# A change to a kernel

A Trainium2 kernel in raw Bass. Each change is traced through the code before it is run; then its result is given, and at the end why.

## The inputs

From the reference program:

~~~python
kernel_name = 'mk_perceiver_d2_seqx_r4_1e10bf'
~~~

The reference program's inputs, by name, type and shape:

~~~text
x: float32 [8, 64, 256]
ctx_1024: float32 [8, 1601, 256]
L0_xattn_Wq: float32 [256, 256]
L0_xattn_Wk: float32 [256, 256]
L0_xattn_Wv: float32 [256, 256]
L0_xattn_Wo: float32 [256, 256]
L0_attn_Wq: float32 [256, 256]
L0_attn_Wk: float32 [256, 256]
L0_attn_Wv: float32 [256, 256]
L0_attn_Wo: float32 [256, 256]
L0_attn_bo: float32 [256]
L0_ffn_Wg: float32 [256, 256]
L0_ffn_bg: float32 [256]
L0_ffn_We: float32 [8, 256, 256]
L0_ffn_be: float32 [8, 256]
L1_xattn_Wq: float32 [256, 256]
L1_xattn_bq: float32 [256]
L1_xattn_Wk: float32 [256, 256]
L1_xattn_bk: float32 [256]
L1_xattn_Wv: float32 [256, 256]
L1_xattn_bv: float32 [256]
L1_xattn_Wo: float32 [256, 256]
L1_xattn_bo: float32 [256]
L1_attn_A: float32 [64, 64]
L1_attn_B: float32 [64, 256]
L1_attn_C: float32 [256, 64]
L1_attn_gamma: float32 [256]
L1_attn_beta: float32 [256]
L1_ffn_router_gate: float32 [8, 256]
L1_ffn_w_gate: float32 [8, 1024, 256]
L1_ffn_router_up: float32 [8, 256]
L1_ffn_w_up: float32 [8, 1024, 256]
L1_ffn_router_down: float32 [8, 1024]
L1_ffn_w_down: float32 [8, 256, 1024]
~~~

## The kernel

This version passes the check below. Parts that the changes do not touch are left out, as marked.

~~~python
from contextlib import ExitStack
import concourse.bass as bass
import numpy as np
from concourse import mybir
F32 = mybir.dt.float32
F16 = mybir.dt.float16
U32 = mybir.dt.uint32
ALU = mybir.AluOpType
ACT = mybir.ActivationFunctionType
AX = mybir.AxisListType
P = 128
D = 256
KC = D // P
B = 8
G = 2 * B
NQ = 64
T = B * NQ
TT = T // P
H = 16
DH = D // H
NP = H // 2
S = 1601
KT = -(-S // P)
HALF = (S + 1) // 2
E = 8
FI = 1024
# ... lines 27 to 33 stand in the diff
M_SCALE = 64.0
LN_EPS = 1e-5
F32_MAX = 3.4028234663852886e38
CLAMP = 1e6
HALVES = [(0, HALF), (HALF, S - HALF)]
TILE_ROWS = [min(P, S - P * k) for k in range(KT)]
QUARTERS = [(0, HALF - HALF // 2), (HALF - HALF // 2, HALF // 2), (HALF, HALF // 2), (HALF + HALF // 2, HALF // 2)]
QW = QUARTERS[0][1]
V_TILES = [range(2 * v, min(2 * v + 2, KT)) for v in range((KT + 1) // 2)]
K_UNITS, V_UNITS = 8, len(V_TILES)
PROLOGUE_UNITS = ("Q K0 K1 P0 P1 K2 P2 K3 P3 V0 P4 P5 K4 P6 P7 K5 P8 K6 P9 V1 P10 K7 P11 N0 P12 N1 P13 N2 P14 P15 "
                  "T N3").split()
# ... lines 46 to 64 left out
PRING = 4
# ... lines 66 to 79 left out
def events(g, k):
    at = KT * g + k
# ... lines 82 to 127 left out
def users_before():
    before, last = {}, {3: ("q32_done", 1)}
    for name in PROLOGUE_UNITS:
        if name == "Q":
            continue
        r, at = (1 if name[0] == "N" else 0), place(name, True)
        before[name, r] = last.get(at)
        last[at] = read_by(name, r)
    before["q_turn", 0, 0], before["q_make", 0, 0] = None, event_read_by("q_turn", 0, 0)
    for g in range(G):
        for k in range(KT):
            for name in STEP_UNITS[k]:
                if name in ("S", "W") or not has_unit(name, g):
                    continue
                r, at = round_of(name, g), 3 if name == "O" else place(name, False)
                before[name, r] = last.get(at)
                last[at] = read_by(name, r)
# ... lines 145 to 149 left out
    last[3] = read_by("O", G - 1)
    for event in LAST:
        if event_read_by(*event):
            before[event] = last[3]
            last[3] = event_read_by(*event)
# ... lines 155 to 161 stand in the diff
    return max([m for m in range(n) if ctx_slot(m) == ctx_slot(n)], default=None)
def ctx_loads(n):
    return sum(ctx_slot(m) == ctx_slot(n) for m in range(n + 1))
def build(nc, d, out):
    with ExitStack() as ctx:
        def sb(stack, name, shape, dt=F32):
            return stack.enter_context(nc.sbuf_tensor(name, shape, dt))
        sems = {}
        def sem(name):
            if name not in sems:
                sems[name] = ctx.enter_context(nc.semaphore(name))
            return sems[name]
        def need(eng, name, value):
            if value > 0:
                eng.wait_ge(sem(name), value)
# ... lines 177 to 186 left out
        small = sb(ctx, "small", [P, 24])
# ... lines 188 to 197 left out
        topi = sb(ctx, "topi", [P, 3 * TT, 8], U32)
        topf = sb(ctx, "topf", [P, 3 * TT, 2])
        pr = sb(ctx, "pr", [P, 3 * TT, 2])
# ... lines 201 to 207 stand in the diff
        ones16 = sb(ctx, "ones16", [P, P], F16)
        xn = sb(ctx, "xn", [P, D])
        xnT = sb(ctx, "xnT", [P, KC, P])
        xh = sb(ctx, "xh", [P, KC, P], F16)
        xl = sb(ctx, "xl", [P, KC, P], F16)
# ... lines 213 to 226 left out
        with ExitStack() as s:
            st_s = sb(s, "st_s", [N, 2, NQ])
# ... lines 229 to 232 left out
            g_f = sb(s, "g_f", [P, D], U32)
        with ExitStack() as s:
            stage0 = sb(s, "stage0", [P, KC * 2 * D])
# ... lines 236 to 243 stand in the diff
        a_w = sb(ctx, "a_w", [P, D])
        a_wT = sb(ctx, "a_wT", [P, KC, P])
        a_z = sb(ctx, "a_z", [P, D])
# ... lines 247 to 268 left out
        ks = [sb(ctx, "ks0", [P, NP, S], F16)]
        with ExitStack() as s:
# ... lines 271 to 273 left out
            ih = sb(s, "ih", [P, IT, T], F16)
            il = sb(s, "il", [P, IT, T], F16)
            i32 = sb(s, "i32", [P, 2, T])
            sg = sb(s, "sg", [P, 3, T])
            ldT = sb(s, "ldT", [E, T])
        ks.append(sb(ctx, "ks1", [P, NP, S], F16))
        c32 = [c32a[:, 0, :], c32a[:, 1, :], c32b[:, 0, :], c32b[:, 1, :]]
        ch = [sb(ctx, f"ch{i}", [P, KC, S], F16) for i in range(2)]
        cl = [sb(ctx, f"cl{i}", [P, KC, S], F16) for i in range(2)]
        kh = sb(ctx, "kh", [P, 2, S], F16)
        kl = sb(ctx, "kl", [P, 2, S], F16)
# ... lines 285 to 292 stand in the diff
        rinv = sb(ctx, "rinv", [P, GROUPS, NQ])
        osum = sb(ctx, "osum", [P, GROUPS, NQ])
        ps = ctx.enter_context(nc.psum_tensor("ps", [P, 8, BANK], F32))
        flat = ps[:, :, :].rearrange("p b c -> p (b c)")
        slot = [flat[:, 2048:2560], flat[:, 2560:3072], flat[:, 3072:4096], flat[:, 1024:2048]]
        mid = ps[:, 3, :]
        pvb = ps[:, 2, 0:GROUPS * NQ].rearrange("p (g q) -> p g q", g=GROUPS)
        block = ctx.enter_context(nc.Block())
        def heads_by_dim(q):
            return q.rearrange("p (a c) -> p c a", a=H).unsqueeze(3).broadcast_to([P, DH, H, 4])
        @block.sync
        def _(sp):
            def load(dst, src, name):
                sp.dma_start(dst, src).then_inc(sem(name), 16)
            def load_ctx(n):
                b, (k0, w), kc = n // 4, HALVES[n % 4 // 2], n % 2
                if ctx_last(n) is not None:
                    sp.wait_ge(sem("clo_done"), ctx_last(n) + 1)
                load(c32[ctx_slot(n)][:, 0:w], d["ctxT"][b, :, kc, k0:k0 + w], f"ctx_in{ctx_slot(n)}")
            def load_stage(z):
                need(sp, "stage_lo", z - 1)
                if z < 2:
                    src = d["wkv"][z].rearrange("p k w c -> p (k w c)")
                elif z < 6:
                    src = d["fw"][:, (z - 2) // 2, 1024 * (z % 2):1024 * (z % 2) + 1024]
                if z < 6:
                    load(stage[z % 2][:, :], src, f"stage_in{z % 2}")
                else:
                    row = d["fb"][:, 1024 * (z % 2):1024 * (z % 2) + 1024]
                    load(stage[z % 2][64:65, :], row, f"stage_in{z % 2}")
                    load(stage[z % 2][96:97, :], row, f"stage_in{z % 2}")
            def restack(r, mt):
# ... lines 325 to 352 stand in the diff
                    load(d["cparts"][b, part], c[b % 2][:, :, :], f"parts_stored{b % 2}")
            def load_parts(r, h):
                u, b, (k0, w) = r % 2, r - B, HALVES[h]
                sp.wait_ge(sem(f"parts_stored{b % 2}"), 32 * (b // 2 + 1))
                sp.wait_ge(sem(f"parts_stored{u}"), 32 * (B // 2))
                sp.wait_ge(sem("v_mm"), V_UNITS * (r - 2) + (4 if h == 0 else V_UNITS))
                need(sp, f"parts_in{h}", 32 * b)
                for part, c in enumerate((ch, cl)):
                    load(c[u][:, :, k0:k0 + w], d["cparts"][b, part, :, :, k0:k0 + w], f"parts_in{h}")
            def event(name, layer, t):
                if name == "q_store":
                    store_queries(layer, t)
                elif name == "a_v":
                    sp.wait_ge(sem("a_v"), t + 1)
                    for n in range(2):
                        load(d["scratch"][2 * t + n].rearrange("h s c -> s h c"),
                             a_v[NQ * n:NQ * n + NQ, :].rearrange("s (h c) -> s h c", h=H), "scratch_out")
                elif name == "a_qk":
                    sp.wait_ge(sem("scratch_out"), 32 * (t + 1))
                    load(a_w[:, :], d["scratch"].rearrange("b h (q s) c -> (b h q) (s c)", q=4)[P * t:P * t + P, :],
                         "a_w_in")
            load(x[:, :, :], d["x"], "x_in")
# ... lines 375 to 382 stand in the diff
            load_high_queries(1)
            load_queries(1)
            restack(0, 1)
# ... lines 386 to 389 left out
            sp.wait_ge(sem("clo_done"), 8)
            load_stage(1)
            load_stage(2)
            load(wg[:, :, :], d["wg"], "wg_in")
            for g in range(G):
                for k in range(KT):
# ... lines 396 to 415 left out
                    if (g, k) == (2, 0):
                        sp.wait_ge(sem("stage_lo"), STAGE_JOBS)
                        load(aw[:, :, :, :], d["aw"], "aw_in")
                        sp.wait_ge(sem("q_mm"), TT)
                        load(wq[:, :, :], d["wq"][1], "wq1_in")
                    if (g, k) == (B, 8):
                        sp.wait_ge(sem("xo_mm"), TT)
                        load(wo[:, :, :], d["wo"][1], "wo1_in")
                    if (g, k) == (B + 3, 0):
                        sp.wait_ge(sem("f_m"), TT)
                        load(rows[:, 0:2, :], d["rows"][:, 4:6, :], "gamma_in")
                    if (g, k) == (G - 1, 1):
                        sp.wait_ge(sem("main_mm"), 2 * KT * (G - 1))
                        for w in range(3):
                            load(w32[:, w, :], d["wgu"][w], f"w_in{w}")
            for w in range(3, 2 * IT):
                sp.wait_ge(sem("wlo_done"), w - 2)
                load(w32[:, w % 3, :], d["wgu"][w], f"w_in{w % 3}")
            for e in range(E):
                w = 2 * IT + e
                sp.wait_ge(sem("wlo_done"), w - 2)
                load(w32[:, w % 3, :], d["wd"][e], f"w_in{w % 3}")
            sp.wait_ge(sem("x_final"), 1)
            load(out, x[:, :, :], "out_done")
            sp.wait_ge(sem("out_done"), 16)
        @block.gpsimd
        def _(pool):
            def load(dst, src, name):
                pool.dma_start(dst, src).then_inc(sem(name), 16)
# ... lines 445 to 447 left out
            def klo(r, ku):
                mt, (k0, w) = ku // 4, QUARTERS[ku % 4]
                pool.wait_ge(sem("khi_done"), K_UNITS * r + ku + 1)
                nc.gpsimd.tensor_tensor(kl[:, mt, k0:k0 + w], k32[:, ku % 2, 0:w], kh[:, mt, k0:k0 + w],
                                        ALU.subtract).then_inc(sem("klo_done"), 1)
            def event(name, layer, t):
                if name == "q_stats":
                    inverse_root(t)
                elif name in ("out", "a_x", "f_end", "g_stats", "m_stats"):
                    to = {"out": "s_" if layer else "a_", "a_x": "f_", "f_end": "q_", "g_stats": "g_",
# ... lines 458 to 463 stand in the diff
            load(sel[:, :], d["sel"], "const_in")
            load(wo[:, :, :], d["wo"][0], "wo0_in")
            load(am[:, 0, :, :], d["am"], "am_in")
            load(bT[:, :, :], d["bT"], "ssm_in")
            load(cT[:, :], d["cT"], "ssm_in")
            load(rw[:, :, :, :], d["rw"], "rw_in")
            load(rdw[:, :, :], d["rdw"], "rw_in")
            pool.wait_ge(sem("half_ready"), 1)
            inverse_root(0)
            nc.gpsimd.memset(v[:, :, :, DH:VW], 1.0).then_inc(sem("v_ones"), 1)
# ... lines 474 to 491 left out
        def _(pe):
            def mm(o, lhsT, rhs, start, stop, shared=False):
                return nc.tensor.matmul(o, lhsT, rhs, start=start, stop=stop, skip_group_check=shared)
# ... lines 495 to 497 left out
            def input_ready(r, h):
                if r < B:
                    pe.wait_ge(sem("clo_done"), 4 * r + 2 * h + 2)
                else:
                    for h_ in range(h + 1):
                        pe.wait_ge(sem(f"parts_in{h_}"), 32 * (r - B + 1))
# ... lines 504 to 513 left out
            def v_unit(r, vu, o):
                layer, u = r // B, r % 2
                input_ready(r, int(P * (V_TILES[vu][-1] + 1) > HALF))
                for i, kt in enumerate(V_TILES[vu]):
                    n = TILE_ROWS[kt]
                    for kc in range(KC):
                        for m, (c, w) in enumerate(((ch, wvh), (ch, wvl), (cl, wvh))):
                            last = mm(o[0:n, D * i:D * i + D], c[u][:, kc, P * kt:P * kt + n], w[layer][:, kc, :],
                                      kc == 0 and m == 0, kc == KC - 1 and m == 2)
                last.then_inc(sem("v_mm"), 1)
            def p_unit(r, i, o):
                j0, quarter = pairs_and_quarter(i)
                k0, w = QUARTERS[quarter]
                mt = j0 // 4
                if i == 0 and r == 0:
                    pe.wait_ge(sem("qbcur_first"), 1)
                elif i == 0:
# ... lines 531 to 538 stand in the diff
                    pe.wait_ge(sem("const_ready"), 1)
                pe.wait_ge(sem("m_ready"), r + 1)
                for j in range(NP):
                    last = mm(o[0:1, P * j:P * j + P], m16[:, j:j + 1], ident16[:, :], True, True)
                last.then_inc(sem("t_mm"), 1)
            def o_unit(r):
                pe.wait_ge(sem("o_copied"), r + 1)
                mm(mid[:, 0:GROUPS * NQ], sel[:, :], osum[:, :, :].rearrange("p g q -> p (g q)"), True,
                   True).then_inc(sem("o_mm"), 1)
            def run_unit(name, r, prologue=False):
# ... lines 549 to 557 left out
                elif letter == "T":
                    t_unit(r, o)
                else:
                    o_unit(r)
# ... lines 562 to 578 stand in the diff
                    need(pe, "o_copied", g)
                if k % 2 == 0:
                    pe.wait_ge(sem("v_done"), V_UNITS * g + k // 2 + 1)
                pe.wait_ge(sem("exp_done"), 2 * KT * g + 2 * k + 2)
# ... lines 583 to 589 stand in the diff
                for kc in range(KC):
                    last = mm(o, lhsT[kc], rhs[kc], kc == 0, kc == KC - 1)
                return last
            def event(name, layer, t):
# ... lines 594 to 597 left out
                if name.endswith("_turn"):
                    pe.wait_ge(sem("xn_ready"), turn_index(name, layer, t) + 1)
                    src = xm[:, t, :] if name[0] == "m" else xn[:, :]
# ... lines 601 to 603 left out
                elif name == "out":
                    if t == 0:
                        pe.wait_ge(sem(f"wo{layer}_in"), 16)
                    pe.wait_ge(sem("oT_done"), 2 * (B * layer + 2 * t + 2))
# ... lines 608 to 616 left out
                elif name == "power":
# ... lines 618 to 622 left out
                    mm(mid[0:N, N:2 * N], am[:, t, 0, :], am[:, t, 1, :], True, True).then_inc(sem("am_mm"), 1)
# ... lines 624 to 645 left out
                elif name == "a_x":
                    mm(mid[:, D:2 * D], a_m[:, :], a_z[:, :], True, True).then_inc(sem("a_x_mm"), 1)
# ... lines 648 to 683 left out
            pe.wait_ge(sem("ones_in"), 32)
# ... lines 685 to 764 left out
        def _(act):
            def split_stage(z):
                act.wait_ge(sem(f"stage_in{z % 2}"), 16 * (z // 2 + 1) if z < 6 else 16 * 5)
                s = stage[z % 2]
                if z < 2:
                    w = s[:, :].rearrange("p (k w c) -> p k w c", k=KC, w=2)
                    nc.scalar.activation(wkh[z][:, :, :], w[:, :, 0, :], ACT.Copy, scale=W_SCALE)
                    ins = nc.scalar.activation(wvh[z][:, :, :], w[:, :, 1, :], ACT.Copy, scale=W_SCALE)
                elif z < 6:
                    ins = nc.scalar.activation(fwh[:, (z - 2) // 2, 1024 * (z % 2):1024 * (z % 2) + 1024], s[:, :],
                                               ACT.Copy, scale=W_SCALE)
                else:
                    act.wait_ge(sem("fb_clear"), 1)
                    for r in (slice(64, 65), slice(96, 97)):
                        ins = nc.scalar.activation(fb[r, 1024 * (z % 2):1024 * (z % 2) + 1024], s[r, :], ACT.Copy,
                                                   scale=W_SCALE)
                ins.then_inc(sem("stage_hi"), 1)
            def split_ctx(n):
                g, i, s = n // 4, n % 4, ctx_slot(n)
                h, kc, u = i // 2, i % 2, g % 2
                k0, w = HALVES[h]
# ... lines 786 to 788 left out
                nc.scalar.activation(ch[u][:, kc, k0:k0 + w], c32[s][:, 0:w], ACT.Copy).then_inc(sem("chi_done"), 1)
            def after_unit(name, r, prologue=False):
                letter, i, layer = name[0], int(name[1:] or 0), r // B
                o = None if letter == "O" else slot[place(name, prologue)]
                if letter in "KN":
# ... lines 794 to 799 left out
                    if layer:
                        func, how["bias"] = ACT.Identity, bias[:, 1, mt:mt + 1]
                    nc.scalar.activation(k32[:, i % 2, 0:w], o[:, 0:w], func, **how).then_inc(sem("k32_done"), 1)
                    nc.scalar.activation(kh[:, mt, k0:k0 + w], o[:, 0:w], func, **how).then_inc(sem("khi_done"), 1)
                elif letter == "V" and layer == 0:
# ... lines 805 to 807 left out
                    need(act, "pv_mm", KT * (r - 1) + kts[-1] + 1)
                    nc.scalar.activation(v[0:n, kts[0]:kts[-1] + 1, :, 0:DH],
                                         o[0:n, 0:D * len(kts)].rearrange("p (k h d) -> p k h d", h=H, d=DH),
                                         ACT.Copy, scale=1 / W_SCALE).then_inc(sem("v_done"), 1)
# ... lines 812 to 826 stand in the diff
                if w == 2 * IT or w == 2 * IT + 1:
                    act.wait_ge(sem("gu_mm"), w - 1)
                elif w > 2 * IT:
# ... lines 830 to 832 left out
                nc.scalar.activation(wh[:, w % 2, :], w32[:, w % 3, :], ACT.Copy, scale=W_SCALE)\
                   .then_inc(sem("whi_done"), 1)
            def event(name, layer, t):
                if name.endswith("_turn"):
# ... lines 837 to 840 left out
                    if name == "f_turn":
                        act.wait_ge(sem("xnT_ready"), m + 1)
                        nc.scalar.activation(xh[:, :, :], xnT[:, :, :], ACT.Copy).then_inc(sem("xh_ready"), 1)
                elif name == "q_make":
# ... lines 845 to 847 left out
                    for mt in range(2):
                        o = mid[:, P * mt:P * mt + P]
                        if layer:
                            ins = nc.scalar.activation(q32[:, mt, :], o, ACT.Identity, bias=bias[:, 0, mt:mt + 1])
                        else:
                            ins = nc.scalar.activation(q32[:, mt, :], o, ACT.Copy)
                    ins.then_inc(sem("q32_done"), 1)
                elif name == "stage":
                    split_stage(t)
                elif name == "power":
                    act.wait_ge(sem("am_mm"), t + 1)
                    nc.scalar.activation(am[:, t + 1, :, :], mid[0:N, 0:2 * N].rearrange("p (w c) -> p w c", w=2),
# ... lines 860 to 866 stand in the diff
                elif name == "a_e":
                    act.wait_ge(sem("a_max"), t + 1)
                    nc.scalar.activation(a_e[:, :], mid[:, 0:H], ACT.Exp, scale=DH ** -0.5, bias=a_s[:, 1:2],
                                         accum_out=a_s[:, 2:3]).then_inc(sem("a_exp"), 1)
                elif name == "a_w":
                    act.wait_ge(sem("a_w_mm"), t + 1)
                    nc.scalar.activation(a_wT[:, :, :], mid[:, 0:D].rearrange("p (k c) -> p k c", k=KC), ACT.Copy)
                    nc.scalar.activation(a_m[:, :], mid[:, D:D + P], ACT.Copy).then_inc(sem("a_wT"), 1)
# ... lines 875 to 878 left out
                elif name[:2] == "f_" and name[2:].isdigit():
# ... lines 880 to 882 left out
                    for n in range(2):
                        q = 8 * t + 2 * i + n
                        need(act, "f_add", q - 3)
                        nc.scalar.activation(f_y[:, q % 4, :], mid[:, D * n:D * n + D], ACT.Relu,
                                             scale=f_w[:, 2 * i + n:2 * i + n + 1]).then_inc(sem("f_r"), 1)
# ... lines 888 to 928 left out
            def inner(it):
# ... lines 930 to 934 left out
                nc.scalar.activation(ih[:, it, :], i32[:, it % 2, :], ACT.Copy).then_inc(sem("ihi_done"), 1)
            def scale_tokens(i):
                r, e = i // E, i % E
                for t in range(TT):
                    ins = nc.scalar.activation(xc[:, 1, t, :], xm[:, t, :], ACT.Copy,
                                               scale=cmb[:, TT * r + t, e:e + 1])
                ins.then_inc(sem("xc_ready1"), 1)
# ... lines 942 to 959 left out
            nc.scalar.activation(ldT[:, :], ps[0:E, 4, :], ACT.Copy).then_inc(sem("ldT_ready"), 1)
# ... lines 961 to 966 left out
        def _(dve):
            chained = [0]
            def link(ins):
                chained[0] += 1
                ins.then_inc(sem("dve_chain"), 1)
# ... lines 972 to 979 left out
            def split_stage(z):
                dve.wait_ge(sem("stage_hi"), z + 1)
                s = stage[z % 2]
                if z < 2:
                    w = s[:, :].rearrange("p (k w c) -> p k w c", k=KC, w=2)
                    for n, (hi, lo) in enumerate(((wkh, wkl), (wvh, wvl))):
                        ins = nc.vector.scalar_tensor_tensor(lo[z][:, :, :], w[:, :, n, :], W_SCALE, hi[z][:, :, :],
                                                             ALU.mult, ALU.subtract)
                else:
# ... lines 989 to 993 left out
                    ins = nc.vector.scalar_tensor_tensor(lo, s, W_SCALE, hi, ALU.mult, ALU.subtract)
                ins.then_inc(sem("stage_lo"), 1)
            def split_ctx(n):
                g, i, s = n // 4, n % 4, ctx_slot(n)
                h, kc, u = i // 2, i % 2, g % 2
                k0, w = HALVES[h]
# ... lines 1000 to 1002 left out
            def after_unit(name, r, prologue=False):
                letter, i, layer = name[0], int(name[1:] or 0), r // B
                o = None if letter == "O" else slot[place(name, prologue)]
                if letter == "V" and layer == 1:
# ... lines 1007 to 1009 left out
                    need(dve, "pv_mm", KT * (r - 1) + kts[-1] + 1)
                    nc.vector.scalar_tensor_tensor(
                        v[0:n, kts[0]:kts[-1] + 1, :, 0:DH],
                        o[0:n, 0:D * len(kts)].rearrange("p (k h d) -> p k h d", h=H, d=DH), 1 / W_SCALE,
                        rows[0:n, 3, :].rearrange("p (h d) -> p h d", h=H).unsqueeze(1)
                        .broadcast_to([n, len(kts), H, DH]), ALU.mult, ALU.add).then_inc(sem("v_done"), 1)
                elif letter == "O":
                    divide(r, 0)
                elif letter == "P":
                    j0, quarter = pairs_and_quarter(i)
                    w = QUARTERS[quarter][1]
# ... lines 1021 to 1027 stand in the diff
                    dve.wait_ge(sem("max_done"), 2 * NP * (r + 1))
                    need(dve, "m_ready", r)
                    nc.vector.reduce_max(m32[:, :], mpart[:, :, :], AX.X).then_inc(sem("m32_done"), 1)
                    dve.wait_ge(sem("m32_done"), r + 1)
                    need(dve, "t_mm", r)
                    nc.vector.tensor_scalar(m16[:, :], m32[:, :], 1 / M_SCALE, None, ALU.mult)\
                      .then_inc(sem("m_ready"), 1)
            def divide(r, half):
                two = slice(2 * half, 2 * half + 2)
                dve.wait_ge(sem("o_mm"), r + 1)
                need(dve, "xo_mm", r // 2)
                nc.vector.reciprocal(rinv[:, two, :], mid[:, 2 * NQ * half:2 * NQ * half + 2 * NQ]
                                     .rearrange("p (g q) -> p g q", g=2)).then_inc(sem(f"o_inverse{half}"), 1)
                dve.wait_ge(sem(f"o_inverse{half}"), r + 1)
                nc.vector.tensor_tensor(oT[:, two, NQ * (r % 2):NQ * (r % 2) + NQ], osum[:, two, :],
                                        rinv[:, two, :], ALU.mult).then_inc(sem("oT_done"), 1)
            def take_sums(r):
                dve.wait_ge(sem("pv_mm"), KT * (r + 1))
                need(dve, "oT_done", 2 * r)
                nc.vector.tensor_copy(osum[:, :, :], pvb).then_inc(sem("o_copied"), 1)
            def split_w(w):
                dve.wait_ge(sem("whi_done"), w + 1)
                nc.vector.scalar_tensor_tensor(wl[:, w % 2, :], w32[:, w % 3, :], W_SCALE, wh[:, w % 2, :],
                                               ALU.mult, ALU.subtract).then_inc(sem("wlo_done"), 1)
            def leading_two(which, n):
                ins = None
                for i in range(3 * TT)[which]:
                    ins = nc.vector.max(top[:, i, :], lgm[:, i, :])
                link(ins)
                for i in range(3 * TT)[which]:
                    ins = nc.vector.max_index(topi[:, i, :], top[:, i, :], lgm[:, i, :])
# ... lines 1059 to 1062 left out
            def combine(which, n):
# ... lines 1064 to 1067 left out
                for i in range(3 * TT)[which]:
                    nc.vector.tensor_scalar(cmb[:, i, :], small[:, SM_IOTA:SM_IOTA + E], topf[:, i, 0:1],
                                            pr[:, i, 0:1], ALU.is_equal, ALU.mult)
                    ins = nc.vector.tensor_scalar(cmb2[:, i, :], small[:, SM_IOTA:SM_IOTA + E], topf[:, i, 1:2],
# ... lines 1072 to 1080 left out
            def event(name, layer, t):
                xt = x[:, t % TT, :]
                if name == "out":
                    dve.wait_ge(sem("xo_mm"), TT * layer + t + 1)
                    ins = nc.vector.tensor_tensor(xt, xt, mid[:, 0:D], ALU.add)
                    ins.then_inc(sem("x_added"), 1)
# ... lines 1087 to 1093 left out
                    norm(stats_index(name, layer, t), xm[:, t, :], xt).then_inc(sem("xn_ready"), 1)
                elif name == "stage":
                    split_stage(t)
                elif name == "w":
# ... lines 1098 to 1104 stand in the diff
                    link(nc.vector.reduce_max(a_s[:, 0:1], mid[:, 0:H], AX.X))
                    nc.vector.tensor_scalar(a_s[:, 1:2], a_s[:, 0:1], -(DH ** -0.5), None, ALU.mult)\
                      .then_inc(sem("a_max"), 1)
                elif name == "a_p":
                    dve.wait_ge(sem("a_exp"), t + 1)
                    link(nc.vector.reciprocal(a_s[:, 3:4], a_s[:, 2:3]))
                    link(nc.vector.tensor_scalar(a_p[:, :], a_e[:, :], a_s[:, 3:4], None, ALU.mult))
                    for n in range(2):
                        ins = nc.vector.tensor_tensor(
                            a_mT[:, NQ * n:NQ * n + NQ].rearrange("p (h q) -> p h q", q=4),
                            a_p[:, :].unsqueeze(2).broadcast_to([P, H, 4]),
                            small[:, SM_MIX + 4 * n:SM_MIX + 4 * n + 4].unsqueeze(1).broadcast_to([P, H, 4]), ALU.mult)
                    ins.then_inc(sem("a_mT"), 1)
# ... lines 1118 to 1130 left out
                elif name == "f_gate":
# ... lines 1132 to 1134 left out
                    nc.vector.tensor_scalar(f_s[:, 0:1], f_s[:, 2:3], -1.0, None, ALU.mult).then_inc(sem("f_m"), 1)
                elif name == "f_pick":
# ... lines 1137 to 1140 left out
                    link(nc.vector.tensor_scalar(f_s[:, 1:2], f_s[:, 2:3], 1 / W_SCALE, None, ALU.mult))
                    nc.vector.tensor_tensor(f_s[:, 2:3], f_s[:, 1:2], f_t[:, 0:1], ALU.mult)
                    link(nc.vector.tensor_scalar(f_m[:, :], f_i[:, 0:1], E - 1, None, ALU.bitwise_and))
                    link(nc.vector.tensor_copy(f_f[:, :], f_m[:, :]))
                    nc.vector.tensor_scalar(f_w[:, :], small[:, SM_IOTA:SM_IOTA + E], f_f[:, 0:1], f_s[:, 2:3],
                                            ALU.is_equal, ALU.mult).then_inc(sem("f_w"), 1)
                elif name in ("f_1", "f_2", "f_3"):
                    add_expert_pair(t, int(name[2]) - 1)
                elif name == "f_end":
                    add_expert_pair(t, 3)
                    dve.wait_ge(sem("f_add"), 8 * t + 8)
                    stats(xt)
# ... lines 1153 to 1166 stand in the diff
                    back = 1 << i
                    dve.wait_ge(sem("scan_mm"), 6 * t + i + 1)
                    nc.vector.tensor_tensor(st_s[:, :, back:NQ], st_s[:, :, back:NQ],
                                            mid[0:N, 0:2 * (NQ - back)].rearrange("n (b q) -> n b q", b=2),
# ... lines 1171 to 1191 left out
                elif name == "r_logits":
# ... lines 1193 to 1196 left out
                    leading_two(slice(t, 2 * TT, TT), t)
                elif name == "r_pick":
                    combine(slice(t, 2 * TT, TT), t)
# ... lines 1200 to 1202 left out
            split_stage(0)
            split_ctx(0)
            split_ctx(1)
# ... lines 1206 to 1212 stand in the diff
            dve.wait_ge(sem("ident_in"), 16)
            nc.vector.tensor_copy(ident16[:, :], ident[:, :]).then_inc(sem("const_ready"), 1)
            for name in PROLOGUE_UNITS:
# ... lines 1216 to 1222 left out
            dve.wait_ge(sem("max_done"), 2 * NP)
            nc.vector.memset(pvb, 0.0).then_inc(sem("pv_clear"), 1)
# ... lines 1225 to 1243 left out
            def scale_tokens(i):
# ... lines 1245 to 1247 left out
                for t in range(TT):
                    ins = nc.vector.tensor_scalar(xc[:, i % 2, t, :], xm[:, t, :], cmb[:, TT * r + t, e:e + 1], None,
                                                  ALU.mult)
                ins.then_inc(sem("xc_ready0"), 1)
# ... lines 1252 to 1262 left out
            for it in range(IT):
# ... lines 1264 to 1274 left out
                nc.vector.scalar_tensor_tensor(i32[:, it % 2, :], u_ps, 1 / (W_SCALE * W_SCALE), sg[:, 1, :],
                                               ALU.mult, ALU.mult).then_inc(sem("inter"), 1)
# ... lines 1277 to 1286 left out
            for e in range(E):
# ... lines 1288 to 1291 left out
                for t in range(TT):
                    o = ps[:, 2 * (e % 2) + t // 2, D * (t % 2):D * (t % 2) + D]
                    ins = nc.vector.scalar_tensor_tensor(x[:, t, :], o, cmb2[:, 2 * TT + t, e:e + 1], x[:, t, :],
                                                         ALU.mult, ALU.add)
                ins.then_inc(sem("y_added"), 1)
            dve.wait_ge(sem("y_added"), E)
            nc.vector.nop().then_inc(sem("x_final"), 1)
def lay_out(a):
# ... lines 1300 to 1315 left out
    d["sel"] = (np.arange(P)[:, None] == np.arange(P) // 32 * 32 + DH).astype(np.float32)
    d["fw"] = a["L0_ffn_We"].transpose(1, 0, 2).reshape(KC, P, E * D).transpose(1, 0, 2)
    d["fb"] = a["L0_ffn_be"].reshape(1, E * D)
    d["wg"] = chunks(a["L0_ffn_Wg"])
    d["am"] = np.stack([a["L1_attn_A"], a["L1_attn_A"].T], 1)
    d["bT"] = chunks(a["L1_attn_B"].T)
    d["cT"] = a["L1_attn_C"].T
    d["rw"] = np.stack([chunks(a["L1_ffn_router_gate"].T), chunks(a["L1_ffn_router_up"].T)], 2)
    d["rdw"] = chunks(a["L1_ffn_router_down"].T)
    gu = np.stack([a["L1_ffn_w_gate"], a["L1_ffn_w_up"]])
    d["wgu"] = gu.reshape(2, E, IT, P, KC, P).transpose(2, 0, 5, 4, 1, 3).reshape(2 * IT, P, KC * E * P)
# ... lines 1327 to 1340 stand in the diff
    from concourse.bass_utils import run_bass_kernel_spmd
    arrays = lay_out({k: np.asarray(w) for k, w in inputs.items()})
    nc = bacc.Bacc("TRN2", target_bir_lowering=False, num_devices=1)
    d = {k: nc.dram_tensor(f"in_{k}", w.shape, mybir.dt.from_np(w.dtype), kind="ExternalInput").ap()
# ... lines 1345 to 1351 stand in the diff
    return r.results[0]["out"].reshape(B, NQ, D)
~~~

## The check

Each version is built for the chip and then run in the instruction-level simulator with its race detector on. The run must end, and the outputs must be finite and agree with the reference within bounds. A version can fail by a data race, a semaphore race, a deadlock, NaN or inf, wrong values, a read of memory that it has not written, or a refusal by the build. The simulator fills memory that was never written with NaN and refuses most reads of bytes that still belong to an earlier tile.

## Change 1, to the kernel above

~~~diff
--- before.py
+++ after.py
@@ -27,7 +27,8 @@
 IT = FI // P
 N = 64
 BANK = 512
-STACK = 96
+SIDE = 64
+PARTS = 4
 VW = DH + 1
 GROUPS = H // 4
 W_SCALE = 256.0
@@ -155,7 +156,7 @@
     return before
 BEFORE = users_before()
 def pairs_and_quarter(i):
-    return (2 * (i // 4), i % 4) if i < NP else (NP // 2 + 2 * (i % 2), (i - NP) // 2)
+    return (i // 4, i % 4) if i < NP else (NP // 2 + i % 2, (i - NP) // 2)
 def ctx_slot(n):
     return n % 4 if n < 2 * 4 else n % 2
 def ctx_last(n):
@@ -201,7 +202,7 @@
         prt = sb(ctx, "prt", [P, 3 * TT, 2])
         cmb = sb(ctx, "cmb", [P, 3 * TT, E])
         cmb2 = sb(ctx, "cmb2", [P, 3 * TT, E])
-        SM_EVEN, SM_IOTA, SM_MIX = 0, 2, 10
+        SM_IOTA, SM_MIX, SM_HEAD = 2, 10, 18
         with ExitStack() as s:
             am = sb(s, "am", [N, 6, 2, N])
         fb = sb(ctx, "fb", [P, E * D], F16)
@@ -236,8 +237,7 @@
             q32 = sb(s, "q32", [P, 2, P])
             qh = sb(s, "qh", [P, 2, P], F16)
             ql = sb(s, "ql", [P, 2, P], F16)
-            qbh = sb(s, "qbh", [P, 2, 2, 2, NQ], F16)
-            qbl = sb(s, "qbl", [P, 2, 2, 2, NQ], F16)
+            qb = sb(s, "qb", [P, 2, 2, 2, 2, NQ], F16)
         a_q = sb(ctx, "a_q", [P, DH, H, 4])
         a_k = sb(ctx, "a_k", [P, D])
         a_v = sb(ctx, "a_v", [P, D])
@@ -285,8 +285,8 @@
         k32 = sb(ctx, "k32", [P, 2, QW])
         v = sb(ctx, "v", [P, KT, H, VW])
         p32 = sb(ctx, "p32", [P, PRING, H * NQ])
-        qcur = [sb(ctx, f"qcur{i}", [STACK + 1, NP, P], F16) for i in range(2)]
-        qbcur = [sb(ctx, f"qbcur{i}", [P, 2, P], F16) for i in range(2)]
+        qcur = [sb(ctx, f"qcur{i}", [P, NP, NQ], F16) for i in range(2)]
+        qbcur = [sb(ctx, f"qbcur{i}", [P, 2, 2, P], F16) for i in range(2)]
         mpart = sb(ctx, "mpart", [P, NP, 4])
         m32 = sb(ctx, "m32", [P, NP])
         m16 = sb(ctx, "m16", [P, NP], F16)
@@ -325,28 +325,29 @@
                 sp.wait_ge(sem("klo_done"), K_UNITS * r + 4 * mt + 4)
                 need(sp, "main_mm", 2 * KT * (r - 1) if r > 1 else 0)
                 for j in range(4):
-                    rr, pair = slice(32 * j, 32 * j + 32), 4 * mt + j
-                    load(ks[r % 2][0:32, pair, :], kh[rr, mt, :], f"stacked{mt}")
-                    load(ks[r % 2][32:64, pair, :], kl[rr, mt, :], f"stacked{mt}")
-                    load(ks[r % 2][64:96, pair, :], kh[rr, mt, :], f"stacked{mt}")
+                    for n, part in enumerate((kh, kl, kh)):
+                        load(ks[r % 2][n + 1:P:PARTS, 4 * mt + j, :], part[32 * j:32 * j + 32, mt, :], f"stacked{mt}")
             def load_queries(r):
                 layer, b = r // B, r % B
-                sp.wait_ge(sem("q_out"), 32 * (TT * layer + b // 2 + 1))
+                sp.wait_ge(sem("q_out"), 48 * (TT * layer + b // 2 + 1))
                 need(sp, "main_mm", 2 * KT * (r - 1) if r > 1 else 0)
-                for row, part in ((0, 0), (32, 0), (64, 1)):
-                    for mt in range(2):
-                        load(qcur[r % 2][row:row + 32, 4 * mt:4 * mt + 4, :],
-                             d["qscratch"][layer, part, :, mt, b, :].rearrange("(j r) c -> r j c", j=4), "qcur_in")
+                if r == 0:
+                    sp.wait_ge(sem("qcur_zero"), 1)
+                for n, part in enumerate((0, 0, 1)):
+                    heads = d["qscratch"][layer, part, :, NQ * b:NQ * b + NQ]
+                    load(qcur[r % 2][n + 1:P:PARTS, :, :], heads.rearrange("(j i) q -> i j q", j=NP), "qcur_in")
             def load_high_queries(r):
                 layer, b = r // B, r % B
-                sp.wait_ge(sem("q_out"), 32 * (TT * layer + b // 2 + 1))
+                sp.wait_ge(sem("q_out"), 48 * (TT * layer + b // 2 + 1))
                 need(sp, "p_mm", 2 * NP * (r - 1) if r > 1 else 0)
-                load(qbcur[r % 2][:, :, :], d["qscratch"][layer, 0, :, :, b, :], f"qbcur_in{r % 2}")
+                load(qbcur[r % 2][:, :, :, :], d["qbscratch"][layer, :, b, :, :, :], f"qbcur_in{r % 2}")
             def store_queries(layer, t):
                 sp.wait_ge(sem("qb_ready"), TT * layer + t + 1)
-                for part, q in enumerate((qbh, qbl)):
-                    load(d["qscratch"][layer, part, :, :, 2 * t:2 * t + 2, :],
-                         q[:, :, :, :, :].rearrange("p m b h q -> p m b (h q)"), "q_out")
+                for part, q in enumerate((qh, ql)):
+                    load(d["qscratch"][layer, part, :, P * t:P * t + P].rearrange("(m p) q -> p m q", m=2), q[:, :, :],
+                         "q_out")
+                load(d["qbscratch"][layer, :, 2 * t:2 * t + 2, :, :, :],
+                     qb[:, :, :, :, :, :].rearrange("p b m w h q -> p b m w (h q)"), "q_out")
             def store_parts(b):
                 sp.wait_ge(sem("clo_done"), 4 * b + 4)
                 for part, c in enumerate((ch, cl)):
@@ -375,8 +376,8 @@
             load_stage(0)
             for n in range(8):
                 load_ctx(n)
-            load(ks[0][STACK:STACK + 1, :, :], d["ones"], "ones_in")
-            load(ks[1][STACK:STACK + 1, :, :], d["ones"], "ones_in")
+            for u in range(2):
+                load(ks[u][0:P:PARTS, :, :], d["ones"], "ones_in")
             store_queries(0, 0)
             load_queries(0)
             restack(0, 0)
@@ -458,6 +459,8 @@
                           "m_stats": "m_"}[name]
                     inverse_root(stats_index(to, 1, t))
             nc.gpsimd.memset(half[:, :], -0.5).then_inc(sem("half_ready"), 1)
+            nc.gpsimd.memset(qcur[0][:, :, :], 0.0)
+            nc.gpsimd.memset(qcur[1][:, :, :], 0.0).then_inc(sem("qcur_zero"), 1)
             load(small[:, :], d["small"], "const_in")
             load(bias[:, :, :], d["bias"], "const_in")
             load(rows[:, :, :], d["rows"][:, 0:4, :], "const_in")
@@ -531,8 +534,9 @@
                     pe.wait_ge(sem(f"qbcur_in{r % 2}"), 16 * ((r + 1) // 2))
                 pe.wait_ge(sem("khi_done"), K_UNITS * r + 4 * mt + quarter + 1)
                 for n in range(2):
-                    rr = slice(32 * (j0 % 4 + n), 32 * (j0 % 4 + n) + 32)
-                    last = mm(o[:, BANK * n:BANK * n + w], qbcur[r % 2][rr, mt, :], kh[rr, mt, k0:k0 + w], True, True)
+                    rr = slice(SIDE * n, SIDE * n + SIDE)
+                    last = mm(o[:, BANK * n:BANK * n + w], qbcur[r % 2][rr, mt, j0 % 2, :], kh[rr, mt, k0:k0 + w], True,
+                              True)
                 last.then_inc(sem("p_mm"), 1)
             def t_unit(r, o):
                 if r == 0:
@@ -562,17 +566,18 @@
             def scores(g, k):
                 n, u = TILE_ROWS[k], g % 2
                 if k == 0:
-                    pe.wait_ge(sem("qcur_in"), 16 * 6 * (g + 1))
+                    pe.wait_ge(sem("qcur_in"), 16 * 3 * (g + 1))
                     pe.wait_ge(sem("row_done"), g + 1)
                     for mt in range(2):
                         pe.wait_ge(sem(f"stacked{mt}"), 16 * 12 * (g + 1))
-                for hb in range(2):
-                    need(pe, "exp_done", 2 * KT * g + 2 * k - 1 + hb)
-                    for jj in range(4):
-                        j = 4 * hb + jj
-                        last = mm(ps[0:n, hb, P * jj:P * jj + P], ks[u][0:STACK + 1, j, P * k:P * k + n], qcur[u][:, j, :],
+                need(pe, "exp_done", 2 * KT * g + 2 * k)
+                for j in range(NP):
+                    for side in range(2):
+                        rr = slice(SIDE * side, SIDE * side + SIDE)
+                        last = mm(ps[0:n, side, NQ * j:NQ * j + NQ], ks[u][rr, j, P * k:P * k + n], qcur[u][rr, j, :],
                                   True, True)
-                    last.then_inc(sem("main_mm"), 1)
+                        if j == NP - 1:
+                            last.then_inc(sem("main_mm"), 1)
             def weigh(g, k):
                 n, buf = TILE_ROWS[k], (KT * g + k) % PRING
                 if k == 0:
@@ -583,7 +588,8 @@
                 for gr in range(GROUPS):
                     for c in range(4):
                         h = 4 * gr + c
-                        last = mm(pvb[32 * c:32 * c + VW, gr, :], v[0:n, k, h, :], p32[0:n, buf, NQ * h:NQ * h + NQ],
+                        at = BANK * (h % 2) + NQ * (h // 2)
+                        last = mm(pvb[32 * c:32 * c + VW, gr, :], v[0:n, k, h, :], p32[0:n, buf, at:at + NQ],
                                   k == 0 and gr == 0, k == KT - 1, True)
                 last.then_inc(sem("pv_mm"), 1)
             def project(o, lhsT, rhs):
@@ -812,15 +818,19 @@
                 elif letter == "T":
                     act.wait_ge(sem("t_mm"), r + 1)
                     need(act, "main_mm", 2 * KT * (r - 1))
-                    nc.scalar.activation(qcur[r % 2][STACK:STACK + 1, :, :],
-                                         o[0:1, :].rearrange("p (j q) -> p j q", j=NP), ACT.Copy, scale=-1.0)\
-                       .then_inc(sem("row_done"), 1)
+                    if r == 0:
+                        act.wait_ge(sem("qcur_zero"), 1)
+                    for side in range(2):
+                        ins = nc.scalar.activation(qcur[r % 2][SIDE * side:SIDE * side + 1, :, :],
+                                                   o[0:1, :].rearrange("p (j s q) -> p s j q", j=NP, s=2)[:, side],
+                                                   ACT.Copy, scale=-1.0)
+                    ins.then_inc(sem("row_done"), 1)
             def exps(g, k):
                 n, step = TILE_ROWS[k], KT * g + k
                 need(act, "pv_mm", step - PRING + 1)
-                for hb in range(2):
-                    act.wait_ge(sem("main_mm"), 2 * step + hb + 1)
-                    nc.scalar.activation(p32[0:n, step % PRING, BANK * hb:BANK * hb + BANK], ps[0:n, hb, :],
+                for side in range(2):
+                    act.wait_ge(sem("main_mm"), 2 * step + side + 1)
+                    nc.scalar.activation(p32[0:n, step % PRING, BANK * side:BANK * side + BANK], ps[0:n, side, :],
                                          ACT.Exp, scale=DH ** -0.5).then_inc(sem("exp_done"), 1)
             def split_w(w):
                 act.wait_ge(sem(f"w_in{w % 3}"), 16 * (w // 3 + 1))
@@ -860,7 +870,7 @@
                                          ACT.Copy).then_inc(sem("am_pow"), 1)
                 elif name == "a_qk":
                     act.wait_ge(sem("stage_lo"), STAGE_JOBS)
-                    act.wait_ge(sem("q_out"), 32 * (TT + t))
+                    act.wait_ge(sem("q_out"), 48 * (TT + t))
                     act.wait_ge(sem("a_qk_mm"), t + 1)
                     nc.scalar.activation(a_q[:, :, :, :], heads_by_dim(mid[:, 0:D]), ACT.Copy)
                     nc.scalar.activation(a_k[:, :], mid[:, D:2 * D], ACT.Copy).then_inc(sem("a_qk"), 1)
@@ -1021,7 +1031,7 @@
                     dve.wait_ge(sem("p_mm"), 2 * NP * r + i + 1)
                     if i == 0:
                         need(dve, "m32_done", r)
-                    nc.vector.reduce_max(mpart[:, j0:j0 + 2, quarter],
+                    nc.vector.reduce_max(mpart[:, j0:j0 + 3:2, quarter],
                                          o.rearrange("p (b c) -> p b c", b=2)[:, :, 0:w],
                                          AX.X).then_inc(sem("max_done"), 1)
                 elif letter == "T":
@@ -1098,7 +1108,7 @@
                     split_w(t)
                 elif name == "a_v":
                     dve.wait_ge(sem("a_v_mm"), t + 1)
-                    dve.wait_ge(sem("q_out"), 32 * (TT + t))
+                    dve.wait_ge(sem("q_out"), 48 * (TT + t))
                     nc.vector.tensor_copy(a_v[:, :], mid[:, 0:D]).then_inc(sem("a_v"), 1)
                 elif name == "a_e":
                     dve.wait_ge(sem("a_e_mm"), t + 1)
@@ -1153,14 +1163,13 @@
                 elif name == "q_store":
                     q = TT * layer + t
                     dve.wait_ge(sem("q32_done"), q + 1)
+                    need(dve, "q_out", 48 * q)
                     link(nc.vector.tensor_copy(qh[:, :, :], q32[:, :, :]))
                     link(nc.vector.tensor_tensor(ql[:, :, :], q32[:, :, :], qh[:, :, :], ALU.subtract))
-                    need(dve, "q_out", 32 * q)
-                    for dst, src in ((qbh, qh), (qbl, ql)):
-                        for side in range(2):
-                            ins = nc.vector.tensor_scalar(dst[:, :, :, side, :],
-                                                          src[:, :, :].rearrange("p m (b q) -> p m b q", b=2),
-                                                          small[:, SM_EVEN + side:SM_EVEN + side + 1], None, ALU.mult)
+                    for n in range(4):
+                        ins = nc.vector.tensor_scalar(qb[:, :, :, n // 2, n % 2, :],
+                                                      qh[:, :, :].rearrange("p m (b q) -> p b m q", b=2),
+                                                      small[:, SM_HEAD + n:SM_HEAD + n + 1], None, ALU.mult)
                     ins.then_inc(sem("qb_ready"), 1)
                 elif name in ("s_0", "s_1", "s_2", "s_3", "s_4", "s_5"):
                     i = int(name[2])
@@ -1206,7 +1215,7 @@
             dve.wait_ge(sem("const_in"), 64)
             event("q_store", 0, 0)
             dve.wait_ge(sem("qb_ready"), 1)
-            nc.vector.tensor_copy(qbcur[0][:, :, :].rearrange("p m (h q) -> p m h q", h=2), qbh[:, :, 0, :, :])\
+            nc.vector.tensor_copy(qbcur[0][:, :, :, :].rearrange("p m w (h q) -> p m w h q", h=2), qb[:, 0, :, :, :, :])\
               .then_inc(sem("qbcur_first"), 1)
             split_ctx(2)
             split_ctx(3)
@@ -1327,14 +1336,15 @@
     d["wd"] = a["L1_ffn_w_down"].reshape(E, D, IT, P).transpose(0, 3, 2, 1).reshape(E, P, IT * D)
     d["ident"] = np.eye(P, dtype=np.float32)
     small = np.zeros((P, 24), np.float32)
-    small[:, 0] = np.arange(P) % 32 < DH
-    small[:, 1] = np.arange(P) % 32 >= DH
     small[:, 2:2 + E] = np.arange(E)
     for n in range(2):
         for q in range(4):
             small[:, 10 + 4 * n + q] = (np.arange(P) // NQ == n) & (np.arange(P) % 4 == q)
+    small[:, 18:22] = np.arange(P)[:, None] // DH % 4 == np.arange(4)
     d["small"] = small
-    d["ones"] = np.full((1, NP, S), M_SCALE, np.float16)
+    ones = np.zeros((2, DH, NP, S), np.float16)
+    ones[:, 0] = M_SCALE
+    d["ones"] = ones.reshape(2 * DH, NP, S)
     return {k: np.ascontiguousarray(w) for k, w in d.items()}
 def kernel(**inputs):
     import concourse.bacc as bacc
@@ -1345,7 +1355,8 @@
          for k, w in arrays.items()}
     d["scratch"] = nc.dram_tensor("scratch", (B, H, NQ, DH), F32, kind="Internal").ap()
     d["cparts"] = nc.dram_tensor("cparts", (B, 2, P, KC, S), mybir.dt.float16, kind="Internal").ap()
-    d["qscratch"] = nc.dram_tensor("qscratch", (2, 2, P, 2, B, 2 * NQ), mybir.dt.float16, kind="Internal").ap()
+    d["qscratch"] = nc.dram_tensor("qscratch", (2, 2, D, T), mybir.dt.float16, kind="Internal").ap()
+    d["qbscratch"] = nc.dram_tensor("qbscratch", (2, P, B, 2, 2, 2 * NQ), mybir.dt.float16, kind="Internal").ap()
     out = nc.dram_tensor("out", (T, D), F32, kind="ExternalOutput").ap()
     build(nc, d, out.rearrange("(t p) c -> p t c", p=P))
     r = run_bass_kernel_spmd(nc, [{f"in_{k}": w for k, w in arrays.items()}], core_ids=[0])
~~~

### Trace

1. The diff, hunk by hunk.
- Constants: STACK goes; SIDE = 64 and PARTS = 4 come.
- `pairs_and_quarter`: j0 becomes 0, 1 or 4, 5.
- SM_EVEN goes; SM_HEAD = 18.
- `qbh`, `qbl` become one `qb` [P,2,2,2,2,64].
- `qcur` becomes [P,8,64], `qbcur` [P,2,2,128].
- `restack`, `load_queries`, `load_high_queries`, `store_queries`: partition-strided DMAs, `q_out` 48 per tile, `qcur_in` 3 DMAs per round, new `qbscratch`.
- `ones` goes to partitions 0:128:4.
- Pool: two memsets and `qcur_zero`.
- `p_unit`, `scores`: K=64 matmuls, `scores` in banks 0 and 1 by side; `weigh`: `p32` columns by side.
- ACT: two row writes, `exps` by side, `q_out` wait at `a_qk`.
- DVE: strided `mpart`, `q_out` wait at `a_v`, `q_store` rewritten, first `qbcur` copy.
- Host: `small` columns 18:22, `ones`, DRAM shapes.

2. Are all rows of `ks[u]` written? `ks[r % 2][n + 1:P:PARTS, ...]` for n = 0,1,2 gives rows 1,5..125; 2,6..126; 3,7..127, 32 rows each, matching `part[32*j:32*j+32]`. Ones fill rows 0,4..124 from `ones` of shape (32, 8, 1601), where index 0 and 16 hold 64.0, the rest 0. Row 16 lands on partition 64. All 128 rows have a writer, and PE's `ones_in` 32 still equals two DMAs. `stacked{mt}` gets 4*3 = 12 DMAs, matching `16 * 12 * (g + 1)`.

3. `qcur` rows: loads fill the same rows 1,2,3 mod 4; source `(j i) q -> i j q` is [32,8,64]. Feature 32j+i lies in q as m*128+p, which is what `"(m p) q -> p m q"` stores; for j=5, i=3: 163 = 128+35, while k uses `kh[32:64, 1]`, row 35. These agree. Pairs of parts: kh·qh, kl·qh, kh·ql, as before. Rows 0 and 64 come from the ACT writes; rows 4..60 and 68..124 only from the memsets, never overwritten. No NaN enters the contraction.

4. Is the memset ordered before those writers? Only the second memset carries `qcur_zero`. The Trainium skill's GPSIMD page says consecutive Pool instructions are not a barrier between cores, but each core finishes its share of one before starting the next, and completion needs all eight. So the second's completion covers the first. SP waits at r == 0 before any `qcur` DMA, and its queue order covers r = 1. ACT waits at r == 0 before its first row write. The memsets have no wait in front, so no cycle arises.

5. DMA legality. The stride of 4 partitions sits in dim 0; later dims stay in the row. The skill's warning concerns non-leading dims stepping partitions, which none does. The `qb` store has shape [P,2,2,2,128] on both sides, contiguous per partition on each (1024 elements), so it can merge. Whether the builder merges is not printed. The first copy `qb[:, 0, :, :, :, :]` has four free dims, also one contiguous 512-element run on each side, and four pairs is the operand form named for engines.

6. `q_out`: three DMAs per tile, 48. Waits: `load_queries` r=0: 48; r=2: 96; r=15: 48*(4+3+1) = 384 = 8 tiles * 48. Could two tiles' stores share the count? DVE waits `48 * q` before writing `qh`, and SP stores only after `qb_ready` q+1, so one tile is in flight at a time. The wait had to move ahead of `qh`, because `qh` and `ql` are now DMA sources; it did.

7. Aliasing: the scope holds stage0 4096 B, q32 1024, qh 512, ql 512, qb 2048, total 8192 as before. Behind it a_q covers stage0, a_k q32, a_v qh+ql, a_w and a_wT qb. `a_v` waits `48 * (TT + t)`, at t=2: 288 = six tiles stored, i.e. layer 0 and layer 1's t=0,1. The store of `ql` is therefore finished before a_v overwrites it. `a_w` is loaded after `scratch_out`, itself after `a_v`. The ACT wait has the same value.

8. P units. `small[:,18+n]` marks p//16%4 == n. `qb[..., n//2, n%2, :]` thus holds, in half s, head 8mt+4s+2w+h. `p_unit` with side n and w = j0%2 gives pair 4mt+2n+w = j0+2n. i=0: pairs 0,2; i=7: j0=1, quarter 3, pairs 1,3; i=8: 4,6; i=15: j0=5, quarter 3, pairs 5,7. `mpart[:, j0:j0+3:2, quarter]` takes 5:8:2 = 5,7, in bounds. Every (pair, quarter) is written once. The `khi_done` count still uses the same mt and quarter. Output partition is (h q).

9. Row write: T output columns are P*j + 64*s + q; `"p (j s q) -> p s j q"` at side gives [1,8,64], into partition 0 or 64. This matches head 2j+side in `qcur` half side. The increment is on the second ACTIVATE of a FIFO engine. The `main_mm` wait before it covers readers of round r-2.

10. Scores. Row tiles 0 and 64 are now used together; could they write one bank? `ps[0:n, side, ...]`: side 0 bank 0, side 1 bank 1. The skill's PSUM page warns of different row tiles into one bank; here each bank has one row tile. P units likewise use BANK*n. Each column block has one start/stop matmul, so the bank-wide bit clear harms no partial sum. k=12: n=65, K=64, M=65, legal sizes.

11. Counts at step 0: PE needs exp_done 0, runs 16 matmuls; j=7 side 0 raises main_mm to 1, side 1 to 2. Matmuls complete in order, so main_mm 1 means bank 0 is full. ACT waits 1 and reads bank 0, then 2 and bank 1. At step 1 PE needs exp_done 2: both banks read. Middle, g=3, k=5: exp_done 88, with 44 steps before. Last, g=15, k=12: 414 of 416. The old second half already had this threshold before main_mm's second increment, so the exp/pv ring of four gains no cycle.

12. `weigh`: h=5 reads 512+128, side 1, j=2; `exps` wrote side 1 at 512..1023 with column 64j. Correct for h=15: 512+448..1023.

13. First `qbcur`: DVE copies b=0 after `qb_ready`; round 1 comes by `qbcur_in1`, round 2 after p_mm 16, when P units of round 0 are done. `qbcur` layout (m w (h q)) equals the `qbscratch` slice. Space: qcur -2048 B, qbcur +1024 B, a net fall.

14. Weighing. No fault followed from the printed lines. The riskiest new access is the PE read of all 64 rows of each `qcur` half, closed by `sp.wait_ge(sem("qcur_zero"), 1)` and its ACT twin; next is reuse of qh/ql as DMA sources, closed by `need(dve, "q_out", 48 * q)`. What remains is how the builder takes the many-dimensional `qb` patterns and how the detector treats interleaved partitions. The forecast is that the version passes.

Verdict before the run: it passes the check (chance of passing: 85 in 100).

### Result

The version failed with a data race.

~~~text
RaceCondition: Single-core race (core 0)
WRITE(qcur1) without proper synchronization with prior op WRITE(qcur1) that updates qcur_in to 736, but this WRITE only waited on qcur_in >= 720. The prior op is SDMA packets on HWDGE queue of SP (qSPDynamicHW) engines 0,1,2,3,4,5,6,7,8,9,10,11,12,13,14,15 (#566 on engine 0).
The two writes touch different bytes of one aligned 4-byte SBUF block, which the hardware read-modify-writes as a unit.
Prior Instruction I-861 :  SP DMACopy wait:S[main_mm]>=364 out=[dt.float16@qcur1_set+512:[[2048, 32], [64, 8], [1, 64]]] in=[dt.float16@qscratch_set+262592:[[512, 32], [16384, 8], [1, 64]]] queue=qSPDynamicHW mode=Copy oob_is_err=True cce_op=AluOpType.bypass single_packet=False ant_dge_precooked=False  update:S[qcur_in]+=16
Current Instruction I-17130 : ACT Activation out=[dt.float16@qcur1_set+32768:[[512, 1], [1, 512]]] in=[dt.float32@ps_set+3136:[[4096, 1], [128, 8], [1, 64]], 0, -1, 0] func=ActivationFunctionType.Copy  update:S[row_done]++1
~~~

## Why change 1 failed

Another version passed the same check. Against the failing version:

~~~diff
--- before.py
+++ after.py
@@ -818,8 +818,7 @@
                 elif letter == "T":
                     act.wait_ge(sem("t_mm"), r + 1)
                     need(act, "main_mm", 2 * KT * (r - 1))
-                    if r == 0:
-                        act.wait_ge(sem("qcur_zero"), 1)
+                    act.wait_ge(sem("qcur_in"), 16 * 3 * (r + 1))
                     for side in range(2):
                         ins = nc.scalar.activation(qcur[r % 2][SIDE * side:SIDE * side + 1, :, :],
                                                    o[0:1, :].rearrange("p (j s q) -> p s j q", j=NP, s=2)[:, side],
~~~

The pair is in round 15. `need(sp, "main_mm", 2 * KT * (r - 1) ...)` gives 26 * 14 = 364, as I-861 shows. The first 15 rounds contribute 15 * 48 = 720, so I-861, the round's first load, raises `qcur_in` to 736. It writes partitions 1, 5, ..., 125 of `qcur1`. I-17130 is the ACT row write at offset 32768 = 64 * 512, partition 64. Before it ACT waits only on `t_mm` and `main_mm` (and on `qcur_zero` at r == 0); nothing waits for this round's load, so only 720 is known.

The deciding rule, a write sharing an aligned 4-byte block, comes from the message. The printed patterns never share a partition: 64 is not 1 modulo 4. The checker likely treats the strided load as a range that spans partition 64. In the kernel before the change the row write was just as unordered, but row `STACK` = 96 lay outside every load's rows 0 to 95.

The repair's `act.wait_ge(sem("qcur_in"), 16 * 3 * (r + 1))` asks for 768, all three loads. It truly orders the writes, though by the printed bytes it mainly satisfies the checker. The SBUF page puts each partition at its own address, so no word is shared and chip harm is unlikely (not run). The dropped `qcur_zero` wait stays implied, since SP passed it before its first load.

On a chip. Only the checker objects to this; by the code and the pages no harm to the result on a chip follows (not run).

The trace in hindsight. Step 9 failed. It checked the ACT row write only against readers ("The `main_mm` wait before it covers readers of round r-2") and never against the loads of the same round into the same buffer. Step 4 ordered the memset before both writers, but did not ask what orders the two writers with each other. Step 3 had already listed the rows of each writer, but only to show that every row is written, not to ask about order.

The code showed the gap: the T branch has no `qcur_in` wait, while `load(qcur[r % 2][n + 1:P:PARTS, :, :], ...)` spans partitions on both sides of row 64, where the old row 96 lay beyond the loads. Step 14 named "how the detector treats interleaved partitions" as open, without a pair or a wait value, and still forecast a pass. The counts in steps 6, 7 and 11 recompute correctly.

To carry over. When a layout change interleaves the partitions of a DMA write with those of an engine write in one buffer, look for a wait between the two writers even if their rows are disjoint; this checker may report such a pair.
